# Earlier second-convolution tap chain, with matching reorders on the four compute queues of the main block

A Trainium2 kernel in raw Bass, reviewed for correctness before it was run.

## The reference

~~~python
import numpy as np
import jax
import jax.numpy as jnp
def _softmax(x, axis=-1):
    return jax.nn.softmax(x, axis=axis)
def _gelu(x):
    return jax.nn.gelu(x, approximate=True)
def _silu(x):
    return jax.nn.silu(x)
def _sigmoid(x):
    return jax.nn.sigmoid(x)
def _layernorm(x, axis=-1, eps=1e-5):
    m = jnp.mean(x, axis=axis, keepdims=True)
    v = jnp.var(x, axis=axis, keepdims=True)
    return (x - m) / jnp.sqrt(v + eps)
def _scatter_add(tgt, idx, src, axis=0):
    return tgt.at[idx].add(src)
def _segment_sum(src, seg, n):
    return jax.ops.segment_sum(src, seg, n)
kernel_name = 'mk_conv_preact_d2_conv_nchw96_4a6551'
def setup_inputs(seed: int = 0):
    np.random.seed(seed)
    _w = jnp.asarray
    def _rec_inputs():
        import jax
        import jax.numpy as jnp
        _gk = jax.random.key(seed)
        x = -4.65e-05 + 0.9999 * jax.random.normal(jax.random.fold_in(_gk, 1), (32, 96, 128, 128), jnp.float32)
        return x
    x = _rec_inputs()
    def _L0_conv_setup():
        import jax, jax.numpy as jnp
        import numpy as np
        DIM = 96
        K = 3
        STRIDE = 1
        PAD = 1
        RED = 4
        BN_EPS = 1e-05
        def _dynamic_weight(x, w1, gamma, beta, running_mean, running_var, w2, b2):
            pooled = jnp.mean(x, axis=(2, 3))
            h1 = pooled @ w1.T
            h1 = (h1 - running_mean) * jax.lax.rsqrt(running_var + BN_EPS) * gamma + beta
            h1 = jax.nn.sigmoid(h1)
            wdyn = h1 @ w2.T + b2
            return wdyn.reshape(x.shape[0], DIM, K, K)
        def _per_sample_depthwise(x, weight, bias):
            def one(xi, wi):
                out = jax.lax.conv_general_dilated(xi[None], wi[:, None], window_strides=(STRIDE, STRIDE), padding=[(PAD, PAD), (PAD, PAD)], dimension_numbers=('NCHW', 'OIHW', 'NCHW'), feature_group_count=DIM)
                return out[0]
            y = jax.vmap(one)(x, weight)
            return y + bias[None, :, None, None]
        key = jax.random.key(seed)
        ks = jax.random.split(key, 8)
        b, c, h, w = (32, DIM, 128, 128)
        cr = DIM // RED
        return {'x': jax.random.normal(ks[0], (b, c, h, w), jnp.float32), 'w1': jax.random.normal(ks[1], (cr, c), jnp.float32) * 0.1, 'gamma': jnp.ones((cr,), jnp.float32), 'beta': jnp.zeros((cr,), jnp.float32), 'running_mean': jax.random.normal(ks[2], (cr,), jnp.float32) * 0.1, 'running_var': jax.random.uniform(ks[3], (cr,), jnp.float32, 0.5, 1.5), 'w2': jax.random.normal(ks[4], (DIM * K * K, cr), jnp.float32) * 0.1, 'b2': jax.random.normal(ks[5], (DIM * K * K,), jnp.float32) * 0.1, 'bias': jnp.zeros((DIM,), jnp.float32)}
    _L0_conv_all = _L0_conv_setup()
    _L0_conv_in = {k: v for k, v in _L0_conv_all.items() if k in ('w1', 'gamma', 'beta', 'running_mean', 'running_var', 'w2', 'b2', 'bias', )}
    del _L0_conv_all
    def _L1_conv_setup():
        import jax, jax.numpy as jnp
        import numpy as np
        import math
        ALPHA = 0.65
        KSIZE = 9
        def _make_y(size):
            ii = jnp.arange(size, dtype=jnp.float32)
            coords = jnp.stack(jnp.meshgrid(ii, ii, indexing='ij'), axis=-1)
            origin = jnp.array([size // 2, size // 2], dtype=jnp.float32)
            return coords - origin
        def _diffusion_kernel(diff_metric, t=1.0):
            y = _make_y(KSIZE)
            z = jnp.einsum('cij,hwj->chwi', diff_metric, y)
            r2 = jnp.sum(z * z, axis=-1)
            alpha = ALPHA
            teff = t ** (1.0 / alpha)
            c1 = 1.0 / math.gamma(1.0 + 1.0 / alpha)
            c2 = math.sqrt(2.0 * c1)
            val = 3.0 * (-2.0 + (1.0 + 2.0 * alpha) * c2) / ((1.0 + 2.0 * alpha) * (-2.0 * c1 + 3.0 * c2))
            tg = c1 * teff
            gauss = 1.0 / (4.0 * math.pi * tg) * jnp.exp(-r2 / (4.0 * tg))
            tp = c2 * math.sqrt(teff)
            poi = math.gamma(1.5) / math.pi ** 1.5 * tp / jnp.power(tp * tp + r2, 1.5)
            return val * gauss + (1.0 - val) * poi
        key = jax.random.key(seed)
        k1, k2 = jax.random.split(key)
        x = jax.random.normal(k1, (16, 96, 224, 224), dtype=jnp.float32)
        bound = math.sqrt(0.5)
        diff_metric = jax.random.uniform(k2, (96, 2, 2), dtype=jnp.float32, minval=-bound, maxval=bound)
        return {'x': x, 'diff_metric': diff_metric}
    _L1_conv_all = _L1_conv_setup()
    _L1_conv_in = {k: v for k, v in _L1_conv_all.items() if k in ('diff_metric', )}
    del _L1_conv_all
    return {
        "x": x,
        "L0_conv_w1": _L0_conv_in["w1"],
        "L0_conv_gamma": _L0_conv_in["gamma"],
        "L0_conv_beta": _L0_conv_in["beta"],
        "L0_conv_running_mean": _L0_conv_in["running_mean"],
        "L0_conv_running_var": _L0_conv_in["running_var"],
        "L0_conv_w2": _L0_conv_in["w2"],
        "L0_conv_b2": _L0_conv_in["b2"],
        "L0_conv_bias": _L0_conv_in["bias"],
        "L1_conv_diff_metric": _L1_conv_in["diff_metric"],
    }
def reference(x, L0_conv_w1, L0_conv_gamma, L0_conv_beta, L0_conv_running_mean, L0_conv_running_var, L0_conv_w2, L0_conv_b2, L0_conv_bias, L1_conv_diff_metric):
    import jax
    import jax.numpy as jnp
    def _L0_conv_ref(x, w1, gamma, beta, running_mean, running_var, w2, b2, bias):
        import jax, jax.numpy as jnp
        import numpy as np
        DIM = 96
        K = 3
        STRIDE = 1
        PAD = 1
        RED = 4
        BN_EPS = 1e-05
        def _dynamic_weight(x, w1, gamma, beta, running_mean, running_var, w2, b2):
            pooled = jnp.mean(x, axis=(2, 3))
            h1 = pooled @ w1.T
            h1 = (h1 - running_mean) * jax.lax.rsqrt(running_var + BN_EPS) * gamma + beta
            h1 = jax.nn.sigmoid(h1)
            wdyn = h1 @ w2.T + b2
            return wdyn.reshape(x.shape[0], DIM, K, K)
        def _per_sample_depthwise(x, weight, bias):
            def one(xi, wi):
                out = jax.lax.conv_general_dilated(xi[None], wi[:, None], window_strides=(STRIDE, STRIDE), padding=[(PAD, PAD), (PAD, PAD)], dimension_numbers=('NCHW', 'OIHW', 'NCHW'), feature_group_count=DIM)
                return out[0]
            y = jax.vmap(one)(x, weight)
            return y + bias[None, :, None, None]
        weight = _dynamic_weight(x, w1, gamma, beta, running_mean, running_var, w2, b2)
        return _per_sample_depthwise(x, weight, bias)
    def _L1_conv_ref(x, diff_metric):
        import jax, jax.numpy as jnp
        import numpy as np
        import math
        ALPHA = 0.65
        KSIZE = 9
        def _make_y(size):
            ii = jnp.arange(size, dtype=jnp.float32)
            coords = jnp.stack(jnp.meshgrid(ii, ii, indexing='ij'), axis=-1)
            origin = jnp.array([size // 2, size // 2], dtype=jnp.float32)
            return coords - origin
        def _diffusion_kernel(diff_metric, t=1.0):
            y = _make_y(KSIZE)
            z = jnp.einsum('cij,hwj->chwi', diff_metric, y)
            r2 = jnp.sum(z * z, axis=-1)
            alpha = ALPHA
            teff = t ** (1.0 / alpha)
            c1 = 1.0 / math.gamma(1.0 + 1.0 / alpha)
            c2 = math.sqrt(2.0 * c1)
            val = 3.0 * (-2.0 + (1.0 + 2.0 * alpha) * c2) / ((1.0 + 2.0 * alpha) * (-2.0 * c1 + 3.0 * c2))
            tg = c1 * teff
            gauss = 1.0 / (4.0 * math.pi * tg) * jnp.exp(-r2 / (4.0 * tg))
            tp = c2 * math.sqrt(teff)
            poi = math.gamma(1.5) / math.pi ** 1.5 * tp / jnp.power(tp * tp + r2, 1.5)
            return val * gauss + (1.0 - val) * poi
        C = x.shape[1]
        kern = _diffusion_kernel(diff_metric, t=1.0)
        rhs = kern[:, None, :, :]
        return jax.lax.conv_general_dilated(x, rhs, window_strides=(1, 1), padding='SAME', dimension_numbers=('NCHW', 'OIHW', 'NCHW'), feature_group_count=C)
    def _gn(v, G=32, eps=1e-5):
        B_, C_, H_, W_ = v.shape
        g = v.reshape(B_, G, C_ // G, H_, W_)
        m = jnp.mean(g, axis=(2, 3, 4), keepdims=True)
        s = jnp.var(g, axis=(2, 3, 4), keepdims=True)
        return ((g - m) / jnp.sqrt(s + eps)).reshape(v.shape)
    def _ln_c(v, eps=1e-6):
        m = jnp.mean(v, axis=1, keepdims=True)
        s = jnp.var(v, axis=1, keepdims=True)
        return (v - m) / jnp.sqrt(s + eps)
    def _ln_t(v, eps=1e-5):
        m = jnp.mean(v, axis=-1, keepdims=True)
        s = jnp.var(v, axis=-1, keepdims=True)
        return (v - m) / jnp.sqrt(s + eps)
    def _to_tokens(v):
        B_, C_, H_, W_ = v.shape
        return v.reshape(B_, C_, H_ * W_).transpose(0, 2, 1)
    def _from_tokens(t, like):
        B_, C_, H_, W_ = like.shape
        return t.transpose(0, 2, 1).reshape(B_, C_, H_, W_)
    x = x + _L0_conv_ref(_gn(x), L0_conv_w1, L0_conv_gamma, L0_conv_beta, L0_conv_running_mean, L0_conv_running_var, L0_conv_w2, L0_conv_b2, L0_conv_bias)
    x = x + _L1_conv_ref(_gn(x), L1_conv_diff_metric)
    return x
_drawn_inputs = setup_inputs
def setup_inputs(seed=0):
    import zlib
    import numpy as np
    out = dict(_drawn_inputs(seed))
    spreads = {'L0_conv_gamma': (1.0, 0.6), 'L0_conv_beta': (0.0, 0.318), 'L0_conv_bias': (0.0, 0.1)}
    factors = {'L0_conv_w1': 200.0, 'L0_conv_running_var': 200.0, 'L0_conv_running_mean': 16.075}
    for name, (base, spread) in spreads.items():
        noise = np.random.default_rng([zlib.crc32(name.encode()), seed]).standard_normal(out[name].shape)
        drawn = base * np.exp(spread * noise) if base else spread * noise
        out[name] = jnp.asarray(drawn.astype(out[name].dtype))
    for name, factor in factors.items():
        out[name] = (out[name] * factor).astype(out[name].dtype)
    return out
~~~

## The kernel before

This version passed the check below.

~~~python
from contextlib import ExitStack
import math
import concourse.bass as bass
from concourse import mybir
F32 = mybir.dt.float32
F16 = mybir.dt.float16
ALU = mybir.AluOpType
ACT = mybir.ActivationFunctionType
AX = mybir.AxisListType
B, C, H, W = 32, 96, 128, 128
G = 32
GC = C // G
IMG = H * W
RED = C // 4
EPS = 1e-5
QB = 4
QUADS = B // QB
XB = 8
XCHUNKS = B // XB
BANK = 512
K0 = 3
P0 = -(-H // K0)
W0 = P0 * K0
K1 = 9
REACH = K1 // 2
STRIPS = 4
SR = H // STRIPS
TR, TCOL = 16, 8
HALVES = SR // TR
TILES = W // TCOL
OR, OC = TR + K1 - 1, TCOL + K1 - 1
BC = BANK // TR
BANKS = HALVES * W // BC
FILL = 4
FILLS = HALVES * TILES // FILL
NC = BC
NCHUNKS = W // NC
SUBS = SR * W // 512
PADDED = H + 2 * B
LOOP = 6
TURNS = C // LOOP
LEAD = 6
SX = 2.0 ** 8
SW = 2.0 ** 16
ALPHA = 0.65
C1 = 1.0 / math.gamma(1.0 + 1.0 / ALPHA)
C2 = math.sqrt(2.0 * C1)
VAL = 3.0 * (-2.0 + (1.0 + 2.0 * ALPHA) * C2) / ((1.0 + 2.0 * ALPHA) * (-2.0 * C1 + 3.0 * C2))
GAUSS = VAL / (4.0 * math.pi * C1)
POISSON = (1.0 - VAL) * math.gamma(1.5) / math.pi ** 1.5 * C2
CHUNKS = 4
CHUNK = IMG // CHUNKS
BN = 512
STATS = CHUNK // BN
def statistics_block(nc, ctx, t, d, sem):
    def sb(name, shape, dt=F32):
        return ctx.enter_context(nc.sbuf_tensor(name, shape, dt))
    piece = [sb(f"piece{i}", [C, CHUNK]) for i in range(CHUNKS)]
    bn = sb("bn", [C, B, CHUNKS * STATS, 6])
    mv = sb("mv", [C, B, 2])
    small = {n: sb(n, [C, B]) for n in ("gmean", "dev", "var", "vare", "sd", "rs", "t1", "t2", "pooled", "hlin", "hsig", "hm")}
    col = {n: sb(n, [C, 1]) for n in ("rve", "rsd", "rr", "c1", "c2", "bnscale")}
    group_sum = sb("group_sum", [C, C])
    w1rep = sb("w1rep", [C, C])
    bnvec = sb("bnvec", [C, 7])
    first_of_group = sb("first_of_group", [C, G])
    wide = sb("wide", [C, G, B])
    ones = sb("ones", [C, H])
    ps = ctx.enter_context(nc.psum_tensor("ps_small", [H, 512], F32))
    pwide = ctx.enter_context(nc.psum_tensor("ps_wide", [H, 2, 512], F32))
    piece_loaded = [sem(f"piece_loaded{i}") for i in range(CHUNKS)]
    piece_read = sem("piece_read")
    consts_loaded = sem("consts_loaded")
    chain = sem("vector_chain")
    psum_ready = sem("psum_ready")
    to_psum = sem("to_psum")
    ones_set = sem("ones_set")
    to_act = sem("to_act")
    act_done = sem("act_done")
    block = ctx.enter_context(nc.Block())
    @block.sync
    def _(sp):
        for dst, src in ((group_sum, d["group_sum"]), (w1rep, d["w1rep"]), (bnvec, d["bnvec"]),
                         (first_of_group, d["first_of_group"]),
                         *((t[n], d[n]) for n in ("biasb", "dm", "y0", "y1", "mask0", "mask1", "classes",
                                                  "w2rot", "average", "ident"))):
            sp.dma_start(dst[:], src).then_inc(consts_loaded, 16)
        for i in range(CHUNKS):
            sp.dma_start(piece[i][:], d["xs"][0, :, i * CHUNK:(i + 1) * CHUNK]).then_inc(piece_loaded[i], 16)
        with sp.Fori(1, B) as b:
            for i in range(CHUNKS):
                sp.wait_ge(piece_read, CHUNKS * (b - 1) + i + 1)
                sp.dma_start(piece[i][:], d["xs"][bass.ds(b, 1), :, i * CHUNK:(i + 1) * CHUNK]
                             .rearrange("a c n -> (a c) n")).then_inc(piece_loaded[i], 16)
    @block.vector
    def _(dve):
        count = [0]
        def link(ins):
            count[0] += 1
            ins.then_inc(chain, 1)
            dve.wait_ge(chain, count[0])
        with dve.Fori(0, B) as b:
            for i in range(CHUNKS):
                dve.wait_ge(piece_loaded[i], 16 * b + 16)
                for j in range(STATS):
                    ins = dve.bn_stats(bn[:, bass.ds(b, 1), i * STATS + j, :].rearrange("c a s -> c (a s)"),
                                       piece[i][:, j * BN:(j + 1) * BN])
                ins.then_inc(piece_read, 1)
        dve.wait_ge(piece_read, B * CHUNKS)
        for b in range(B):
            ins = dve.bn_aggr(mv[:, b, :], bn[:, b, :, :].rearrange("c n s -> c (n s)"))
        link(ins)
        s = small
        dve.tensor_copy(s["t1"][:], mv[:, :, 0]).then_inc(to_psum, 1)
        dve.wait_ge(psum_ready, 1)
        link(dve.tensor_scalar(s["gmean"][:], ps[0:C, 0:B], 1.0 / GC, None, ALU.mult))
        link(dve.tensor_tensor(s["dev"][:], mv[:, :, 0], s["gmean"][:], ALU.subtract))
        link(dve.tensor_tensor(s["t2"][:], s["dev"][:], s["dev"][:], ALU.mult))
        dve.tensor_tensor(s["var"][:], s["t2"][:], mv[:, :, 1], ALU.add).then_inc(to_psum, 1)
        dve.wait_ge(psum_ready, 2)
        dve.tensor_scalar(s["vare"][:], ps[0:C, B:2 * B], 1.0 / GC, EPS, ALU.mult, ALU.add).then_inc(to_act, 1)
        dve.wait_ge(act_done, 1)
        link(dve.reciprocal(s["rs"][:], s["sd"][:]))
        link(dve.tensor_tensor(s["t1"][:], s["rs"][:], s["rs"][:], ALU.mult))
        link(dve.tensor_tensor(s["t2"][:], s["t1"][:], s["vare"][:], ALU.mult))
        link(dve.tensor_scalar(s["t1"][:], s["t2"][:], -0.5, 1.5, ALU.mult, ALU.add))
        link(dve.tensor_tensor(s["hm"][:], s["rs"][:], s["t1"][:], ALU.mult))
        link(dve.tensor_copy(s["rs"][:], s["hm"][:]))
        dve.tensor_tensor(s["pooled"][:], s["dev"][:], s["rs"][:], ALU.mult).then_inc(to_psum, 1)
        dve.wait_ge(consts_loaded, 16 * 14)
        dve.tensor_scalar(col["rve"][:], bnvec[:, 3:4], EPS, None, ALU.add).then_inc(to_act, 1)
        dve.wait_ge(act_done, 2)
        link(dve.reciprocal(col["rr"][:], col["rsd"][:]))
        link(dve.tensor_tensor(col["c1"][:], col["rr"][:], col["rr"][:], ALU.mult))
        link(dve.tensor_tensor(col["c2"][:], col["c1"][:], col["rve"][:], ALU.mult))
        link(dve.tensor_scalar(col["c1"][:], col["c2"][:], -0.5, 1.5, ALU.mult, ALU.add))
        link(dve.tensor_tensor(col["c2"][:], col["rr"][:], col["c1"][:], ALU.mult))
        link(dve.tensor_tensor(col["bnscale"][:], col["c2"][:], bnvec[:, 0:1], ALU.mult))
        dve.wait_ge(psum_ready, 3)
        dve.tensor_scalar(s["hlin"][:], ps[0:C, 2 * B:3 * B], bnvec[:, 2:3], col["bnscale"][:, 0:1],
                          ALU.subtract, ALU.mult).then_inc(to_act, 1)
        dve.wait_ge(act_done, 3)
        link(dve.tensor_scalar(s["hm"][:], s["hsig"][:], bnvec[:, 4:5], bnvec[:, 5:6], ALU.mult, ALU.add))
        fog = first_of_group[:].unsqueeze(2).broadcast_to([C, G, B])
        dve.tensor_tensor(wide[:], fog, s["gmean"][:].unsqueeze(1).broadcast_to([C, G, B]), ALU.mult).then_inc(to_psum, 1)
        dve.wait_ge(psum_ready, 4)
        pw = pwide[:].rearrange("p a n -> p (a n)")
        link(dve.tensor_scalar(t["negmean"][:], pw, -1.0, None, ALU.mult))
        dve.tensor_tensor(wide[:], fog, s["rs"][:].unsqueeze(1).broadcast_to([C, G, B]), ALU.mult).then_inc(to_psum, 1)
        dve.wait_ge(psum_ready, 5)
        link(dve.tensor_tensor(t["hidden"][:], pw[0:C, :].rearrange("p (g b) -> p g b", b=B),
                               s["hm"][:].unsqueeze(1).broadcast_to([C, G, B]), ALU.mult))
        hid = t["hidden"][:].rearrange("p g b -> p (g b)")
        link(dve.tensor_scalar(hid, hid, bnvec[:, 6:7], None, ALU.add))
    @block.scalar
    def _(act):
        act.wait_ge(to_act, 1)
        nc.scalar.activation(small["sd"][:], small["vare"][:], ACT.Sqrt).then_inc(act_done, 1)
        act.wait_ge(to_act, 2)
        nc.scalar.activation(col["rsd"][:], col["rve"][:], ACT.Sqrt).then_inc(act_done, 1)
        act.wait_ge(to_act, 3)
        nc.scalar.activation(small["hsig"][:], small["hlin"][:], ACT.Sigmoid, bias=bnvec[:, 1:2]).then_inc(act_done, 1)
    @block.gpsimd
    def _(pool):
        nc.gpsimd.memset(ones[:], 1.0).then_inc(ones_set, 1)
    @block.tensor
    def _(pe):
        pe.wait_ge(consts_loaded, 16 * 14)
        pe.wait_ge(ones_set, 1)
        steps = ((group_sum, small["t1"], 0), (group_sum, small["var"], B), (w1rep, small["pooled"], 2 * B))
        for n, (lhs, rhs, at) in enumerate(steps):
            pe.wait_ge(to_psum, n + 1)
            nc.tensor.matmul(ps[0:C, at:at + B], lhs[:], rhs[:], start=True, stop=True).then_inc(psum_ready, 1)
        for n in range(2):
            pe.wait_ge(to_psum, 4 + n)
            for a in range(2):
                ins = nc.tensor.matmul(pwide[:, a, :], ones[:], wide[:].rearrange("c g b -> c (g b)")[:, a * 512:(a + 1) * 512],
                                       start=True, stop=True)
            ins.then_inc(psum_ready, 1)
def main_block(nc, ctx, t, d, sem):
    def sb(name, shape, dt=F32):
        return ctx.enter_context(nc.sbuf_tensor(name, shape, dt))
    xt = [sb(f"xt{k}", [H, XB, W]) for k in range(XCHUNKS)]
    band0 = [sb(f"band0_{i}", [H, QB * K0, W0]) for i in range(2)]
    wmix = [sb(f"wmix{i}", [C, B * K0 * K0]) for i in range(2)]
    wrow = [sb(f"wrow{i}", [H, B * K0 * K0]) for i in range(2)]
    x1row = sb("x1row", [H, B, W])
    strip = [sb(f"strip{j}", [H, SR, W]) for j in range(LOOP)]
    norm = [sb(f"norm{i}", [H, NC // TCOL, SR, TCOL]) for i in range(2)]
    tile_hi = sb("tile_hi", [H, HALVES * TILES, PADDED], F16)
    tile_lo = sb("tile_lo", [H, HALVES * TILES, PADDED], F16)
    taps_hi = [sb(f"taps_hi{i}", [H, OC, OR], F16) for i in range(2)]
    taps_lo = [sb(f"taps_lo{i}", [H, OC, OR], F16) for i in range(2)]
    zr = [sb(f"zr{i}", [H, OR]) for i in range(2)]
    zc = [sb(f"zc{i}", [H, OC]) for i in range(2)]
    za, zb, zd, ze = (sb(n, [H, OC * OR]) for n in ("za", "zb", "zd", "ze"))
    bnp = sb("bnp", [H, GC * SUBS, 6])
    n_sub = GC * SUBS
    dvp = sb("dvp", [H, n_sub, 2])
    sqp = sb("sqp", [H, n_sub, 2])
    vap = sb("vap", [H, n_sub, 2])
    col = {n: sb(n + "1", [H, 1]) for n in ("msum", "vsum", "gm", "vare", "sd", "rs", "s1", "s2", "s3")}
    scale = [sb(f"scale{i}", [H, 1]) for i in range(2)]
    offset = [sb(f"offset{i}", [H, 1]) for i in range(2)]
    def psum(name, shape):
        return ctx.enter_context(nc.psum_tensor(name, shape, F32))
    p0 = [psum(f"p0_{i}", [H, QB, W]) for i in range(2)]
    pt = [psum(f"pt{i}", [H, FILL, H]) for i in range(2)]
    p1 = [psum(f"p1_{i}", [H, BC, TR]) for i in range(2)]
    pw = psum("pw", [H, BANK])
    pst = psum("pst", [H, BANK])
    x_loaded = [sem(f"x_loaded{k}") for k in range(XCHUNKS)]
    centred = sem("centred")
    mixed = sem("mixed")
    taps0_ready = sem("taps0_ready")
    wrow_copied = sem("wrow_copied")
    band0_built = sem("band0_built")
    conv0_quad = sem("conv0_quad")
    evac0_done = sem("evac0_done")
    stripped = sem("stripped")
    bn_done = sem("bn_done")
    mean_local = sem("mean_local")
    mean_ready = sem("mean_ready")
    mean_chain = sem("mean_chain")
    var_sum = sem("var_sum")
    var_local = sem("var_local")
    var_ready = sem("var_ready")
    vare_ready = sem("vare_ready")
    sd_ready = sem("sd_ready")
    scale_chain = sem("scale_chain")
    scales_ready = sem("scales_ready")
    norm_done = sem("norm_done")
    turned = sem("turned")
    hi_done = sem("hi_done")
    lo_done = sem("lo_done")
    pads_zero = sem("pads_zero")
    r2_chain = sem("r2_chain")
    r2_ready = sem("r2_ready")
    s_ready = sem("s_ready")
    root_ready = sem("root_ready")
    taps_chain = sem("taps_chain")
    conv1_bank = sem("conv1_bank")
    evac1_done = sem("evac1_done")
    stored = [sem(f"stored{j}") for j in range(LOOP)]
    block = ctx.enter_context(nc.Block())
    def tiles_of(f):
        first = f % HALVES * TILES + f // HALVES * FILL
        return slice(first, first + FILL)
    def banks_over(f):
        return HALVES * min(f // HALVES + 2, W // BC)
    def known(v):
        return isinstance(v, int)
    class Unit:
        def __init__(self, turn, j):
            self.turn, self.j = turn + j // LOOP, j % LOOP
            self.u = LOOP * self.turn + self.j
            self.slot = self.j % 2
            self.c = self.j % GC
            self.group = LOOP // GC * self.turn + self.j // GC
            self.gslot = self.j // GC % 2
            self.real = not known(self.u) or 0 <= self.u < C
    def need(eng, s, value):
        if not known(value) or value > 0:
            eng.wait_ge(s, value)
    def units(eng, step):
        for j in range(-LEAD, LOOP):
            step(j // LOOP, j % LOOP)
        with eng.Fori(1, TURNS - 1) as turn:
            for j in range(LOOP):
                now = eng.alloc_register(f"turn_of_step{j}")
                eng.reg_mov(now, turn)
                step(eng.snap(now, min_val=1, max_val=TURNS - 2), j)
        for j in range(LOOP):
            step(TURNS - 1, j)
    @block.sync
    def _(sp):
        def load(v):
            for k in range(XCHUNKS):
                need(sp, conv0_quad, QUADS * (v.u - 1) + XB // QB * (k + 1))
                src = d["x_rows"][bass.ds(v.u, 1), :, XB * k:XB * (k + 1), :]
                sp.dma_start(xt[k][:], src.rearrange("a h b w -> h (a b) w")).then_inc(x_loaded[k], 16)
        def store(v):
            need(sp, evac1_done, BANKS * (v.u + 1))
            for q in range(STRIPS):
                dst = d["out_strips"][bass.ds(v.u, 1), q, :, :]
                sp.dma_start(dst.rearrange("a b n -> (a b) n"),
                             strip[v.j][B * q:B * (q + 1), :, :].rearrange("p r w -> p (r w)")).then_inc(stored[v.j], 16)
        def step(turn, j):
            a, o = Unit(turn, j), Unit(turn, j + 6)
            if o.real:
                load(o)
            if a.real:
                store(a)
        units(sp, step)
        for s in stored:
            sp.wait_ge(s, 16 * STRIPS * TURNS)
    @block.scalar
    def _(act):
        def centre(v, k):
            need(act, x_loaded[k], 16 * (v.u + 1))
            for b in range(XB):
                ins = nc.scalar.activation(xt[k][:, b, :], xt[k][:, b, :], ACT.Identity,
                                           bias=t["negmean"][:, bass.ds(B * v.group + XB * k + b, 1)])
            ins.then_inc(centred, 1)
        def root(v):
            need(act, vare_ready, v.group + 1)
            nc.scalar.activation(col["sd"][:], col["vare"][:], ACT.Sqrt).then_inc(sd_ready, 1)
        def normalise(v, k):
            need(act, scales_ready, v.group + 1)
            need(act, turned, FILLS * v.u + HALVES * (k - 1))
            nc.scalar.activation(norm[k % 2][:].rearrange("p i r s -> p r i s"),
                                 strip[v.j][:, :, NC * k:NC * (k + 1)].rearrange("p r (i s) -> p r i s", s=TCOL),
                                 ACT.Identity, bias=offset[v.gslot][:, 0:1],
                                 scale=scale[v.gslot][:, 0:1]).then_inc(norm_done, 1)
        def high(v, f):
            need(act, turned, FILLS * v.u + f + 1)
            need(act, conv1_bank, BANKS * (v.u - 1) + banks_over(f))
            nc.scalar.activation(tile_hi[:, tiles_of(f), B:B + H], pt[f % 2][:], ACT.Copy).then_inc(hi_done, 1)
        def tap_parts(v):
            need(act, s_ready, v.u + 1)
            nc.scalar.activation(zb[:], za[:], ACT.Sqrt).then_inc(root_ready, 1)
            need(act, taps_chain, 9 * v.u)
            nc.scalar.activation(ze[:], zd[:], ACT.Exp, scale=-1.0 / (4.0 * C1)).then_inc(root_ready, 1)
        def step(turn, j):
            a, n, w, o = Unit(turn, j), Unit(turn, j + 1), Unit(turn, j + 5), Unit(turn, j + 6)
            if a.real:
                high(a, 4)
                high(a, 5)
            if w.real:
                centre(w, 2)
            if a.real:
                high(a, 6)
                high(a, 7)
            if w.real:
                centre(w, 3)
            if n.real:
                if j % GC == GC - 1:
                    root(n)
                tap_parts(n)
                normalise(n, 0)
                normalise(n, 1)
                high(n, 0)
                high(n, 1)
            if o.real:
                centre(o, 0)
            if n.real:
                normalise(n, 2)
                high(n, 2)
                high(n, 3)
            if o.real:
                centre(o, 1)
            if n.real:
                normalise(n, 3)
        units(act, step)
    @block.gpsimd
    def _(pool):
        def mix(v):
            need(pool, taps0_ready, v.u - 1)
            shape = [C, B, K0 * K0]
            w2c = t["w2rot"][:, bass.ds(K0 * K0 * v.u, K0 * K0)]
            hid = t["hidden"][:].rearrange("k g b -> k (g b)")[:, bass.ds(B * v.group, B)]
            nc.gpsimd.tensor_tensor(wmix[v.slot][:].rearrange("k (b r) -> k b r", b=B),
                                    w2c.unsqueeze(1).broadcast_to(shape),
                                    hid.unsqueeze(2).broadcast_to(shape), ALU.mult).then_inc(mixed, 1)
        def band(v, q):
            need(pool, wrow_copied, v.u + 1)
            need(pool, conv0_quad, QUADS * v.u + q - 1)
            n = QB * K0
            shape = [H, n, P0, K0]
            taps = wrow[v.slot][:, q * n * K0:(q + 1) * n * K0].rearrange("p (n j) -> p n j", j=K0)
            nc.gpsimd.tensor_tensor(band0[q % 2][:].rearrange("p n (a j) -> p n a j", j=K0),
                                    t["mask0"][:].rearrange("p (a j) -> p a j", j=K0).unsqueeze(1).broadcast_to(shape),
                                    taps.unsqueeze(2).broadcast_to(shape), ALU.mult).then_inc(band0_built, 1)
        def distance(v):
            base = 6 * v.u
            full = [H, OC, OR]
            def entry(i, n):
                return t["dm"][:, bass.ds(4 * v.u + i, 1)].broadcast_to([H, n])
            need(pool, r2_ready, v.u)
            for i in range(2):
                nc.gpsimd.tensor_tensor(zr[i][:], entry(2 * i, OR), t["y0"][:], ALU.mult)
                ins = nc.gpsimd.tensor_tensor(zc[i][:], entry(2 * i + 1, OC), t["y1"][:], ALU.mult)
                ins.then_inc(r2_chain, 1)
            need(pool, taps_chain, 9 * v.u)
            for i, z in enumerate((za, zd)):
                need(pool, r2_chain, base + 2 + i)
                nc.gpsimd.tensor_tensor(z[:].rearrange("p (x y) -> p x y", x=OC), zr[i][:].unsqueeze(1).broadcast_to(full),
                                        zc[i][:].unsqueeze(2).broadcast_to(full), ALU.add).then_inc(r2_chain, 1)
            for i, z in enumerate((za, zd)):
                need(pool, r2_chain, base + 3 + i)
                nc.gpsimd.tensor_tensor(z[:], z[:], z[:], ALU.mult).then_inc(r2_chain, 1)
            need(pool, r2_chain, base + 6)
            nc.gpsimd.tensor_tensor(zd[:], za[:], zd[:], ALU.add).then_inc(r2_ready, 1)
        def step(turn, j):
            n, w, o = Unit(turn, j + 1), Unit(turn, j + 5), Unit(turn, j + 6)
            for q in range(QUADS):
                if w.real:
                    band(w, q)
                if q == 1 and n.real:
                    distance(n)
                if q == 2 and o.real:
                    mix(o)
        units(pool, step)
    @block.vector
    def _(dve):
        def copy_wrow(v):
            need(dve, taps0_ready, v.u + 1)
            need(dve, band0_built, QUADS * (v.u - 1))
            dve.tensor_copy(wrow[v.slot][:], pw[:, 0:B * K0 * K0]).then_inc(wrow_copied, 1)
        def evac0(v, q):
            need(dve, conv0_quad, QUADS * v.u + q + 1)
            if q == 0:
                need(dve, stripped, XCHUNKS * v.u)
            mean = t["negmean"][:, bass.ds(B * v.group + QB * q, QB)].unsqueeze(2).broadcast_to([H, QB, W])
            dve.scalar_tensor_tensor(x1row[:, QB * q:QB * (q + 1), :], p0[q % 2][:], t["biasb"][:, bass.ds(v.u, 1)],
                                     mean, ALU.add, ALU.subtract).then_inc(evac0_done, 1)
        def turn_rows(v, i):
            if i == 0:
                need(dve, evac0_done, QUADS * (v.u + 1))
                need(dve, stored[v.j], 16 * STRIPS * v.turn)
            cols = slice(W // XCHUNKS * i, W // XCHUNKS * (i + 1))
            dve.transpose(strip[v.j][:, :, cols].rearrange("p r w -> p w r"),
                          x1row[:, :, cols].rearrange("p b w -> p w b")).then_inc(stripped, 1)
        def stats(v, i):
            if i == 0:
                need(dve, stripped, XCHUNKS * (v.u + 1))
                if v.c == 0:
                    need(dve, var_local, v.group)
            rows = SR // SUBS
            dve.bn_stats(bnp[:, SUBS * v.c + i, :], strip[v.j][:, rows * i:rows * (i + 1), :]
                         .rearrange("p r w -> p (r w)")).then_inc(bn_done, 1)
        def local_mean(v):
            need(dve, bn_done, SUBS * GC * (v.group + 1))
            need(dve, mean_ready, v.group)
            dve.tensor_reduce(col["msum"][:], bnp[:, :, 1:6:3], AX.XY, ALU.add).then_inc(mean_local, 1)
        def local_var(v):
            base = 3 * v.group
            need(dve, mean_ready, v.group + 1)
            need(dve, scales_ready, v.group)
            dve.tensor_copy(col["gm"][:], pst[:, 0:1]).then_inc(mean_chain, 1)
            need(dve, mean_chain, base + 1)
            dve.tensor_scalar(dvp[:], bnp[:, :, 1:6:3], col["gm"][:, 0:1], None, ALU.subtract).then_inc(mean_chain, 1)
            need(dve, mean_chain, base + 2)
            dve.tensor_tensor(sqp[:], dvp[:], dvp[:], ALU.mult).then_inc(mean_chain, 1)
            need(dve, mean_chain, base + 3)
            dve.scalar_tensor_tensor(vap[:], bnp[:, :, 2:6:3], 2.0 / BANK, sqp[:], ALU.mult, ALU.add).then_inc(var_sum, 1)
            need(dve, var_sum, v.group + 1)
            dve.tensor_reduce(col["vsum"][:], vap[:], AX.XY, ALU.add).then_inc(var_local, 1)
        def scales(v, part):
            base = 5 * v.group
            if part == 0:
                need(dve, var_ready, v.group + 1)
                dve.tensor_scalar(col["vare"][:], pst[:, 1:2], EPS, None, ALU.add).then_inc(vare_ready, 1)
                return
            need(dve, vare_ready, v.group + 1)
            need(dve, sd_ready, v.group + 1)
            dve.reciprocal(col["rs"][:], col["sd"][:]).then_inc(scale_chain, 1)
            need(dve, scale_chain, base + 1)
            dve.tensor_tensor(col["s1"][:], col["rs"][:], col["rs"][:], ALU.mult).then_inc(scale_chain, 1)
            need(dve, scale_chain, base + 2)
            dve.tensor_tensor(col["s2"][:], col["s1"][:], col["vare"][:], ALU.mult).then_inc(scale_chain, 1)
            need(dve, scale_chain, base + 3)
            dve.tensor_scalar(col["s3"][:], col["s2"][:], -0.5 * SX, 1.5 * SX, ALU.mult, ALU.add).then_inc(scale_chain, 1)
            need(dve, scale_chain, base + 4)
            need(dve, norm_done, NCHUNKS * GC * (v.group - 1))
            dve.tensor_tensor(scale[v.gslot][:], col["rs"][:], col["s3"][:], ALU.mult).then_inc(scale_chain, 1)
            need(dve, scale_chain, base + 5)
            dve.scalar_tensor_tensor(offset[v.gslot][:], col["gm"][:], -1.0, scale[v.gslot][:], ALU.mult,
                                     ALU.mult).then_inc(scales_ready, 1)
        def low(v, f):
            need(dve, hi_done, FILLS * v.u + f + 1)
            need(dve, conv1_bank, BANKS * (v.u - 1) + banks_over(f))
            dve.tensor_tensor(tile_lo[:, tiles_of(f), B:B + H], pt[f % 2][:], tile_hi[:, tiles_of(f), B:B + H],
                              ALU.subtract).then_inc(lo_done, 1)
        def tap_sum(v):
            need(dve, r2_ready, v.u + 1)
            dve.tensor_scalar(za[:], zd[:], C2 * C2, None, ALU.add).then_inc(s_ready, 1)
        def taps1(v, first, last):
            base = 9 * v.u
            taps_h = taps_hi[v.slot][:].rearrange("p x y -> p (x y)")
            taps_l = taps_lo[v.slot][:].rearrange("p x y -> p (x y)")
            steps = (
                lambda: dve.reciprocal(zd[:], zb[:]),
                lambda: dve.tensor_tensor(zd[:], zd[:], za[:], ALU.mult),
                lambda: dve.tensor_tensor(zb[:], zb[:], zd[:], ALU.add),
                lambda: dve.tensor_tensor(zb[:], zb[:], za[:], ALU.mult),
                lambda: dve.reciprocal(zd[:], zb[:]),
                lambda: dve.scalar_tensor_tensor(ze[:], ze[:], GAUSS / (2.0 * POISSON), zd[:], ALU.mult, ALU.add),
                lambda: dve.scalar_tensor_tensor(zb[:], ze[:], 2.0 * POISSON * SW, t["mask1"][:], ALU.mult, ALU.mult),
                lambda: dve.tensor_copy(taps_h, zb[:]),
                lambda: dve.tensor_tensor(taps_l, zb[:], taps_h, ALU.subtract),
            )
            for k in range(first, last):
                if k == 0:
                    need(dve, root_ready, 2 * v.u + 2)
                need(dve, taps_chain, base + k)
                steps[k]().then_inc(taps_chain, 1)
        def evac1(v, i):
            need(dve, conv1_bank, BANKS * v.u + i + 1)
            w, h = divmod(i, HALVES)
            part = strip[v.j][:, TR * h:TR * (h + 1), BC * w:BC * (w + 1)]
            dve.scalar_tensor_tensor(part, p1[i % 2][:].rearrange("p c r -> p r c"), 1.0 / (SX * SW), part,
                                     ALU.mult, ALU.add).then_inc(evac1_done, 1)
        for z in (tile_hi, tile_lo):
            dve.memset(z[:, :, 0:B], 0.0)
            ins = dve.memset(z[:, :, B + H:PADDED], 0.0)
        ins.then_inc(pads_zero, 1)
        stats_by = (0, 0, 0, 2, 4, 5, 6, 7, 8)
        taps1_by = (0, 0, 0, 0, 1, 4, 5, 7, 9)
        def step(turn, j):
            a, n, m = Unit(turn, j), Unit(turn, j + 1), Unit(turn, j + 4)
            w, o = Unit(turn, j + 5), Unit(turn, j + 6)
            scaling = j % GC == GC - 1 and n.real
            if scaling:
                local_mean(n)
            if a.real:
                low(a, 4)
                low(a, 5)
            if m.real:
                turn_rows(m, 0)
                turn_rows(m, 1)
            if a.real:
                evac1(a, 0)
            if m.real:
                turn_rows(m, 2)
                turn_rows(m, 3)
            for i in range(BANKS):
                if i == 1 and a.real:
                    low(a, 6)
                    low(a, 7)
                if i == 2 and n.real:
                    tap_sum(n)
                if i == 3 and scaling:
                    scales(n, 1)
                if i > 0 and a.real:
                    evac1(a, i)
                if w.real:
                    evac0(w, i)
                if i == 0 and scaling:
                    local_var(n)
                if i == 1 and scaling:
                    scales(n, 0)
                if i == 4 and n.real:
                    low(n, 0)
                    low(n, 1)
                if i == 5 and o.real:
                    copy_wrow(o)
                if i == 6 and n.real:
                    low(n, 2)
                    low(n, 3)
                if m.real:
                    for k in range(stats_by[i], stats_by[i + 1]):
                        stats(m, k)
                if n.real:
                    taps1(n, taps1_by[i], taps1_by[i + 1])
        units(dve, step)
    @block.tensor
    def _(pe):
        def taps0(v):
            need(pe, mixed, v.u + 1)
            need(pe, wrow_copied, v.u)
            nc.tensor.matmul(pw[:, 0:B * K0 * K0], t["classes"][:], wmix[v.slot][:], start=True, stop=True).then_inc(taps0_ready, 1)
        def conv0(v, q):
            need(pe, centred, XCHUNKS * v.u + q // 2 + 1)
            need(pe, band0_built, QUADS * v.u + q + 1)
            need(pe, evac0_done, QUADS * v.u + q - 1)
            for b in range(QB):
                image = xt[QB * q // XB][:, (QB * q + b) % XB, :]
                for k, dx in enumerate((1, 0, 2)):
                    a, e = max(0, 1 - dx), W - max(0, dx - 1)
                    ins = nc.tensor.matmul(p0[q % 2][:, b, a:e], band0[q % 2][:, b * K0 + dx, 0:H],
                                           image[:, a + dx - 1:e + dx - 1], start=k == 0, stop=k == 2)
            ins.then_inc(conv0_quad, 1)
        def turn(v, f):
            need(pe, norm_done, NCHUNKS * v.u + f // 2 + 1)
            need(pe, lo_done, FILLS * v.u + f - 1)
            for i in range(FILL):
                tile = norm[f // 2 % 2][:, i, TR * (f % 2):TR * (f % 2 + 1), :].rearrange("p r s -> p (r s)")
                ins = nc.tensor.transpose(pt[f % 2][:, i, :], tile, t["ident"][:])
            ins.then_inc(turned, 1)
        def conv1(v, i):
            need(pe, evac1_done, BANKS * v.u + i - 1)
            w, h = divmod(i, HALVES)
            fills = FILLS * v.u + min(HALVES * (w + 2), FILLS)
            need(pe, hi_done, fills)
            need(pe, lo_done, fills)
            need(pe, taps_chain, 9 * (v.u + 1))
            out = p1[i % 2]
            sources = ((h, 0, 0, TR, REACH), (1 - h, h - 1, 0, REACH, OR - REACH), (1 - h, h, TR - REACH, TR, 0))
            left = BC * w
            whole = range(left // TCOL, (left + BC) // TCOL)
            tiles = [k for k in (*whole, whole[0] - 1, whole[-1] + 1) if 0 <= k < TILES]
            work = []
            for k in tiles:
                a = max(left, TCOL * k - REACH)
                e = min(left + BC, TCOL * k + TCOL + REACH)
                s = a - (TCOL * k - REACH)
                for half, shift, r0, r1, tap in sources:
                    data = slice(B + B * shift, B + B * shift + H)
                    dst = out[:, a - left:e - left, r0:r1]
                    hi, lo = (z[:, half * TILES + k, data] for z in (tile_hi, tile_lo))
                    th, tl = (z[v.slot][:, s:s + e - a, tap:tap + r1 - r0] for z in (taps_hi, taps_lo))
                    work += [(dst, hi, th), (dst, hi, tl), (dst, lo, th)]
            for n, (dst, data, taps) in enumerate(work):
                ins = nc.tensor.matmul(dst, data, taps, start=n == 0, stop=n == len(work) - 1, skip_group_check=True)
            ins.then_inc(conv1_bank, 1)
        def mean(v):
            need(pe, mean_local, v.group + 1)
            nc.tensor.matmul(pst[:, 0:1], t["average"][:], col["msum"][:], start=True, stop=True).then_inc(mean_ready, 1)
        def var(v):
            need(pe, var_local, v.group + 1)
            nc.tensor.matmul(pst[:, 1:2], t["average"][:], col["vsum"][:], start=True, stop=True).then_inc(var_ready, 1)
        pe.wait_ge(pads_zero, 1)
        def step(turn_, j):
            a, n, w, o = Unit(turn_, j), Unit(turn_, j + 1), Unit(turn_, j + 5), Unit(turn_, j + 6)
            scaling = j % GC == GC - 1 and n.real
            if a.real:
                turn(a, 4)
                turn(a, 5)
            for i in range(BANKS):
                if a.real:
                    conv1(a, i)
                if i == 0 and scaling:
                    mean(n)
                if i == 1 and scaling:
                    var(n)
                if w.real:
                    conv0(w, i)
                if i == 0 and a.real:
                    turn(a, 6)
                    turn(a, 7)
                if i == 4 and o.real:
                    taps0(o)
                if i in (4, 6) and n.real:
                    turn(n, i - 4)
                    turn(n, i - 3)
        units(pe, step)
def build(nc, d):
    with ExitStack() as ctx:
        def sem(name):
            return ctx.enter_context(nc.semaphore(name))
        def sb(name, shape, dt=F32):
            return ctx.enter_context(nc.sbuf_tensor(name, shape, dt))
        d["xs"] = d["x"].rearrange("b c h w -> b c (h w)")
        d["x_rows"] = d["x"].rearrange("b c h w -> c h b w")
        d["out_strips"] = d["out"].rearrange("b c (q r) w -> c q b (r w)", q=STRIPS)
        t = {
            "negmean": sb("negmean", [H, G * B]),
            "hidden": sb("hidden", [C, G, B]),
            "w2rot": sb("w2rot", [C, C * K0 * K0]),
            "mask0": sb("mask0", [H, W0]),
            "mask1": sb("mask1", [H, OC * OR]),
            "classes": sb("classes", [C, H]),
            "average": sb("average", [H, H]),
            "ident": sb("ident", [H, H]),
            "biasb": sb("biasb", [H, C]),
            "dm": sb("dm", [H, C * 4]),
            "y0": sb("y0", [H, OR]),
            "y1": sb("y1", [H, OC]),
        }
        with ExitStack() as inner:
            statistics_block(nc, inner, t, d, sem)
        with ExitStack() as inner:
            main_block(nc, inner, t, d, sem)
def constants():
    import numpy as np
    p = np.arange(H)
    c = np.arange(C)
    k = c % 32
    out = {
        "group_sum": (c[:, None] // GC == c[None, :] // GC).astype(np.float32),
        "first_of_group": (c[:, None] == GC * np.arange(G)[None, :]).astype(np.float32),
        "classes": (c[:, None] // 32 == p[None, :] % K0).astype(np.float32),
    }
    h = np.arange(W0)
    out["mask0"] = ((abs(h[None, :] - p[:, None]) <= K0 // 2) & (h[None, :] < H)).astype(np.float32)
    out["average"] = ((p[:, None] % B == p[None, :] % B) / (STRIPS * 2 * GC * SUBS)).astype(np.float32)
    out["ident"] = np.eye(H, dtype=np.float32)
    y0 = p[:, None] // TCOL - np.arange(OR)[None, :] + REACH
    y1 = p[:, None] % TCOL - np.arange(OC)[None, :] + REACH
    out["y0"], out["y1"] = y0.astype(np.float32), y1.astype(np.float32)
    inside = (abs(y1)[:, :, None] <= REACH) & (abs(y0)[:, None, :] <= REACH)
    out["mask1"] = inside.reshape(H, OC * OR).astype(np.float32)
    out["ones_k"] = np.stack([k < RED, k == RED, k == RED + 1], 1).astype(np.float32)
    return out
def kernel(x, L0_conv_w1, L0_conv_gamma, L0_conv_beta, L0_conv_running_mean, L0_conv_running_var,
           L0_conv_w2, L0_conv_b2, L0_conv_bias, L1_conv_diff_metric):
    import numpy as np
    import concourse.bacc as bacc
    from concourse.bass_utils import run_bass_kernel_spmd as run
    f = np.float32
    con = constants()
    w1rep = np.zeros((C, K0, 32), f)
    w1rep[:, :, 0:RED] = np.asarray(L0_conv_w1).T[:, None, :]
    vec = np.zeros((K0, 32, 7), f)
    vec[:, :, 3] = 1.0
    for n, v in enumerate((L0_conv_gamma, L0_conv_beta, L0_conv_running_mean, L0_conv_running_var)):
        vec[:, 0:RED, n] = np.asarray(v)[None, :]
    vec[:, :, 4:7] = con.pop("ones_k").reshape(K0, 32, 3)
    w2 = np.asarray(L0_conv_w2).reshape(C, K0, K0, RED)
    b2 = np.asarray(L0_conv_b2).reshape(C, K0, K0)
    w2rot = np.zeros((K0, 32, C, K0, K0), f)
    for r in range(K0):
        for j in range(K0):
            dy = (r - j + 1) % K0
            w2rot[r, 0:RED, :, :, j] = w2[:, dy, :, :].transpose(2, 0, 1)
            w2rot[r, RED, :, :, j] = b2[:, dy, :]
            if dy == 1:
                w2rot[r, RED + 1, :, 1, j] = 1.0
    arrays = {
        "x": np.ascontiguousarray(x),
        "w1rep": w1rep.reshape(C, C),
        "bnvec": vec.reshape(C, 7),
        "w2rot": w2rot.reshape(C, C * K0 * K0),
        "biasb": np.broadcast_to(np.asarray(L0_conv_bias), (H, C)).copy(),
        "dm": np.broadcast_to(np.asarray(L1_conv_diff_metric).reshape(C, 4), (H, C, 4)).reshape(H, 4 * C).copy(),
        **con,
    }
    nc = bacc.Bacc("TRN2", target_bir_lowering=False, num_devices=1)
    d = {n: nc.dram_tensor(f"in_{n}_dram", a.shape, mybir.dt.from_np(a.dtype), kind="ExternalInput").ap()
         for n, a in arrays.items()}
    d["out"] = nc.dram_tensor("out_0_dram", (B, C, H, W), F32, kind="ExternalOutput").ap()
    build(nc, d)
    r = run(nc, [{f"in_{n}_dram": a for n, a in arrays.items()}], core_ids=[0])
    return r.results[0]["out_0_dram"]
~~~

## The change

The change starts the computation of the second convolution's taps earlier in each pipeline step, so the chain ends before the step's last bank. GpSimd computes the squared distances after its first band and the mix after its second. VectorE takes the tap sum one bank earlier and spreads the nine tap steps over banks 2 to 6, and ScalarE issues the square root and exponential before the last centring. The variance matmul and the `vare` step of the group scale move slightly later, so that conv0 of the same bank goes first.

~~~diff
--- before.py
+++ after.py
@@ -330,14 +330,15 @@
                 centre(w, 2)
             if a.real:
                 high(a, 6)
                 high(a, 7)
+            if n.real:
+                tap_parts(n)
             if w.real:
                 centre(w, 3)
             if n.real:
                 if j % GC == GC - 1:
                     root(n)
-                tap_parts(n)
                 normalise(n, 0)
                 normalise(n, 1)
                 high(n, 0)
                 high(n, 1)
@@ -395,11 +396,11 @@
             n, w, o = Unit(turn, j + 1), Unit(turn, j + 5), Unit(turn, j + 6)
             for q in range(QUADS):
                 if w.real:
                     band(w, q)
-                if q == 1 and n.real:
+                if q == 0 and n.real:
                     distance(n)
-                if q == 2 and o.real:
+                if q == 1 and o.real:
                     mix(o)
         units(pool, step)
     @block.vector
     def _(dve):
@@ -505,9 +506,9 @@
             dve.memset(z[:, :, 0:B], 0.0)
             ins = dve.memset(z[:, :, B + H:PADDED], 0.0)
         ins.then_inc(pads_zero, 1)
         stats_by = (0, 0, 0, 2, 4, 5, 6, 7, 8)
-        taps1_by = (0, 0, 0, 0, 1, 4, 5, 7, 9)
+        taps1_by = (0, 0, 0, 1, 4, 5, 7, 9, 9)
         def step(turn, j):
             a, n, m = Unit(turn, j), Unit(turn, j + 1), Unit(turn, j + 4)
             w, o = Unit(turn, j + 5), Unit(turn, j + 6)
             scaling = j % GC == GC - 1 and n.real
@@ -527,9 +528,9 @@
             for i in range(BANKS):
                 if i == 1 and a.real:
                     low(a, 6)
                     low(a, 7)
-                if i == 2 and n.real:
+                if i == 1 and n.real:
                     tap_sum(n)
                 if i == 3 and scaling:
                     scales(n, 1)
                 if i > 0 and a.real:
@@ -537,9 +538,9 @@
                 if w.real:
                     evac0(w, i)
                 if i == 0 and scaling:
                     local_var(n)
-                if i == 1 and scaling:
+                if i == 2 and scaling:
                     scales(n, 0)
                 if i == 4 and n.real:
                     low(n, 0)
                     low(n, 1)
@@ -621,12 +622,12 @@
                 if a.real:
                     conv1(a, i)
                 if i == 0 and scaling:
                     mean(n)
+                if w.real:
+                    conv0(w, i)
                 if i == 1 and scaling:
                     var(n)
-                if w.real:
-                    conv0(w, i)
                 if i == 0 and a.real:
                     turn(a, 6)
                     turn(a, 7)
                 if i == 4 and o.real:
~~~

## The check

The check is the build for the chip, then a run in the instruction-level simulator with its race detector on. The run must end, and the outputs must be finite and agree with the reference within bounds. The ways it can end:

A. it passes
B. a data race: two accesses to the same memory (SBUF, PSUM or DRAM) that nothing orders, a PSUM bank conflict among them
C. a semaphore race: a wait that different increments can meet, or an increment or clear that is not ordered with a wait and can change what the wait sees
D. deadlock or hang: instructions wait on each other for ever, whether the build finds the cycle, the simulator stops, or the run times out
E. NaN or inf turns up in an output or on the way
F. wrong values: finite, but they differ from the reference by more than the check allows
G. a read of memory that was never written or still holds another tile's data, or an access out of bounds
H. the build refuses the kernel: no space, an operand or instruction that the hardware rules do not allow, or a check of the builder such as low-precision accumulation
I. the chip stops the program with an error

## The review, before the run

Only program order changes. No wait value, increment, shape or operand differs. The questions are whether some queue order now closes a cycle, and whether an old order silently protected a buffer. In a step, a=j, n=j+1, m=j+4, w=j+5, o=j+6.

**Deadlock, ScalarE against VectorE (least trusted).**
- `tap_parts(n)` now precedes `centre(w, 3)` and `root(n)`. It waits for `s_ready >= n+1`, which comes from `tap_sum(n)` at i=1.
- Ahead of that on VectorE stand `local_mean(n)`, `low(a,4..7)`, `turn_rows(m,0..3)`, `evac1(a,0)`, `evac0(w,0)` and `local_var(n)`.
- The lows need `high(a,4..7)`, all ahead of `tap_parts` on ScalarE.
- `evac0(w,0)` needs `centre(w,0)` from the previous step and `band(w,0)`, which precedes `distance(n)`.
- `local_var` needs `mean(n)`, issued right after `conv1(a,0)`. None of these needs `centre(w,3)`.
- `centre(w,3)` is first needed by conv0(w,6), where `q // 2 + 1` is 4.

**Scaling steps.**
- `var(n)` now follows conv0(w,1), which needs `band(w,1)`, now behind `distance(n)`.
- `distance(n)` waits for `taps_chain >= 9n`, completed in VectorE's previous step, so it depends on nothing in this step beyond `band(w,0)`.
- VectorE then runs `scales(n,0)` at i=2, `taps1` step 0 at i=2 and `scales(n,1)` at i=3.
- ScalarE runs `tap_parts`, `centre(w,3)`, `root`. The two orders agree.
- `normalise(n,0)` waits for scales(n,1), and PE needs it only at `turn(n,0)`, i=4.

**GpSimd.**
- `mix(o)` waits for `taps0_ready >= o-1`, meaning taps0(o-2), issued two steps back. That protects the two `wmix` slots.
- `taps0(o)` stays at i=4 and its `mixed` count arrives earlier.
- `band` keeps `conv0_quad >= 8w+q-1`, so the `band0` pair is safe.

**za, zb, zd, ze (single copies).**
- `distance` writes za and zd only after `taps_chain >= 9n`. Step 0 of the previous unit waited for `root_ready`, so ScalarE's reads are covered too.
- The Sqrt write to zb follows `s_ready`, which follows `r2_ready`, which follows that same taps_chain wait.
- The Exp write to ze has its own `need(act, taps_chain, 9 * v.u)`.
- zr and zc are guarded by `need(pool, r2_ready, v.u)`.

**taps_hi, taps_lo.**
- Steps 7 and 8 move from i=7 to i=6 and write slot n%2, last read by conv1(a-1).
- `evac1(a,0)` already waited for `conv1_bank >= 8a+1`, so every conv1(a-1) bank is finished. conv1(a) reads the other slot. Units 0 and 1 have no earlier reader.

**Counts.**
- `taps1_by` has nine entries and yields (0,1), (1,4), (4,5), (5,7), (7,9), then empty. That is nine increments a unit, matching `9 * v.u`.
- `root_ready` gains 2 and `r2_chain` 6 per unit, as before.
- `centred` is still issued per unit as 0, 1, 2, 3, so `4w + q//2 + 1` still names the right chunk. The issue orders of `hi_done` and `norm_done` are unchanged.

**PSUM.**
- The eight banks are p0, pt and p1 (two each), pw and pst.
- In pst, `var` waits for `var_local`, after the `gm` copy. The next `mean` waits for a `mean_local` issued after the `scales` read, whose completion VectorE has itself observed through `vare_ready`.
- pt is read by `low` only after `hi_done`, and rewritten only after `lo_done`.

**bnp.** stats(m) of the next group starts at i=2, after local_var at i=0, and waits for `var_local`.

**Prologue and epilogue.** At j=-1, n=0 is real and a is not; the same chain holds with the zero-valued waits skipped. At the end w and o vanish first. `distance(n)` then runs without bands, `tap_sum` still finds it, and j=5 of the last turn has no real n and so no scaling.

**Numerics, space.** Formulas, dtypes and allocations are untouched. ScalarE interleaves Sqrt and Exp differently, which costs table loads only. Slightly different register live ranges are a small build risk.

A 0.92, B 0.02, C 0.01, D 0.03, E 0.003, F 0.007, G 0.003, H 0.005, I 0.002

Forecast: A

## The result

The version passed the check.

## An earlier try

An earlier version of this change failed with a data race:

~~~text
RaceCondition: Single-core race (core 0)
WRITE(zd) without proper synchronization with prior op READ(zd) which is Activation instruction #157, but this WRITE is only synchronized with Activation instructions through #156.
Prior Instruction I-1267 : ACT Activation out=[dt.float32@ze_set:[[384, 128], [1, 384]]] in=[dt.float32@zd_set:[[384, 128], [1, 384]], 0, -0.3415686711180031, 0] func=ActivationFunctionType.Exp  update:S[root_ready]++1
Current Instruction I-5402 : DVE Reciprocal wait:S[root_ready]>=1 out=[dt.float32@zd_set:[[384, 128], [1, 384]]] in=[dt.float32@zb_set:[[384, 128], [1, 384]]]  update:S[taps_chain]++1
~~~

From that version to this one:

~~~diff
--- before.py
+++ after.py
@@ -492,8 +492,8 @@
                 lambda: dve.tensor_tensor(taps_l, zb[:], taps_h, ALU.subtract),
             )
             for k in range(first, last):
-                if k in (0, 5):
-                    need(dve, root_ready, 2 * v.u + 1 + k // 5)
+                if k == 0:
+                    need(dve, root_ready, 2 * v.u + 2)
                 need(dve, taps_chain, base + k)
                 steps[k]().then_inc(taps_chain, 1)
         def evac1(v, i):
~~~

## Which parts matter

Each of these was run through the same check:

- the change without its part at lines 334 to 334 (from `if w.real:`) of the kernel before: deadlocked ("DeadlockException: Deadlock detected! / simulate(): machine quiescent with 35 timeline(s) still parked — deadlock: /   core 0 I-1277: parked on SemWait { wait: SyncWait { sync_type: semaphore, id: 134, ant_name: Some("scales_ready"), wait_mode: sem_ge_imm, wait_value: Some(1), wait_reg: None }, receive_overhead_ns: 8 }")
- the change without its part at lines 339 to 339 (from `tap_parts(n)`) of the kernel before: failed with a data race ("RaceCondition: Single-core race (core 0) / WRITE(zb) without proper synchronization with prior op READ(zb) which is DVE instruction #1178, but this WRITE is only synchronized with DVE instructions through #1175. / Prior Instruction I-5473 : DVE Reciprocal wait:S[root_ready]>=2 out=[dt.float32@zd_set:[[384, 128], [1, 384]]] in=[dt.float32@zb_set:[[384, 128], [1, 384]]]  update:S[taps_chain]++1")
- the change without its part at lines 399 to 401 (from `if q == 1 and n.real:`) of the kernel before: passed the check

## Why

The version holds because the new order still gives every wait a producer that is reached, and because the waits on the scratch buffers `za`, `zb`, `zd` and `ze` keep their full values.

**`zd` inside one unit.** ScalarE's Exp reads `zd`: `nc.scalar.activation(ze[:], zd[:], ACT.Exp, ...)`. VectorE's tap step 0 overwrites it: `dve.reciprocal(zd[:], zb[:])`. `tap_parts` increments `root_ready` twice per unit, first after Sqrt and then after Exp. Step 0 waits for `2 * v.u + 2`, so both are finished.

The earlier try waited in step 0 for `2 * v.u + 1 + k // 5`, which is 1 for unit 0. That covers Sqrt only. The tool reported the Reciprocal's write of `zd` against the Exp's read, synchronized through Activation #156 while the read is #157. Waiting for `2 * v.u + 2` already in step 0, in place of the split wait at steps 0 and 5, is the only difference between that try and this passing version.

**`zb` and the single call of `tap_parts`.** The Sqrt write of `zb` is ordered after the previous unit's readers through `s_ready`, `r2_ready` and `need(pool, taps_chain, 9 * v.u)`. It is not ordered after the same unit's step 0, so it may run only once per unit.

With the old call left in as well, `tap_parts(n)` runs twice, and the second Sqrt again waits only for `s_ready`. The run reported a write of `zb` against the Reciprocal that waits for `root_ready>=2`, which is unit 0 (2·0+2).

The writer was synchronized through DVE #1175 and the Reciprocal is #1178. In the code, `scales(n, 0)` at i=2 is followed by two `stats` and then step 0. A gap of three fits a writer ordered by `root(n)`'s wait on `vare_ready`, if waits are not numbered. The report as printed does not show the writing instruction.

**The tap chain ahead of `scales(n, 1)`.** On ScalarE the scaling step runs `tap_parts(n)`, `centre(w, 3)`, `root(n)`, `normalise(n, 0)`. On VectorE it runs `tap_sum(n)` at i=1, `scales(n, 0)` and then tap step 0 at i=2, and `scales(n, 1)` at i=3. Each wait between these two queues has its producer ahead of it on the other engine.

With the new call left out, `tap_parts` is never issued. ScalarE goes through `root(n)` and then waits in `normalise(n, 0)` for `scales_ready`. VectorE stands at tap step 0, waiting for a `root_ready` that nothing increments, with `scales(n, 1)` still behind it. ScalarE therefore waits for VectorE, and VectorE waits for a missing producer. The printed park, `scales_ready` with value 1, fits group 0. VectorE's own park is not printed and is read from the code.

**Position after `high(a, 7)`.** At i=1 VectorE runs `low(a, 6)` and `low(a, 7)` before `tap_sum(n)`, and they wait for `hi_done`. If `tap_parts(n)` stood ahead of `high(a, 6)`, ScalarE would wait for `s_ready` while VectorE waited for `hi_done`. That slip was not run.

**GpSimd.** With `distance` left at q == 1 and `mix` at q == 2, the check still passed. That move is not needed for correctness with the rest of the change in place.

**Not settled.** The moves of `tap_sum`, `taps1_by`, `scales(n, 0)`, `conv0` and `var` were not run separately. No timing is shown, so whether the kernel became faster is open.

## On a chip

The pass does not show speed, nor what the new interleaving of Sqrt, Identity, Copy and Exp on ScalarE costs. The Trainium skill's "ScalarE: Activation LUTs" page says that Exp and Sqrt lie in different table sets, costs about 2.7 µs per switch, and says both are table fits that are not exact to fp32. Whether the simulator models those fits is not shown.

## The review in hindsight

The forecast was right. The deciding step was tracing both queues around the moved `tap_parts(n)`: "None of these needs `centre(w,3)`", followed by the scaling step, where "The two orders agree." The run without the new call deadlocks with a park on `scales_ready`, which fits ScalarE at this place; that run drops the call altogether, so it does not test a wrong order.

One real gap remains in the section on za, zb, zd and ze. The review covers the write of `zd` by `distance` against the previous unit ("Step 0 of the previous unit waited for `root_ready`, so ScalarE's reads are covered too"). It never works out step 0's own write of `zd` against the Exp of the same unit.

That pair is exactly what failed in the earlier try. Its guard is the `+ 2` in `need(dve, root_ready, 2 * v.u + 2)`, set against two increments per `tap_parts`. The review counted that `root_ready` "gains 2", but did not say which access the second increment protects. That wait and the two increments are the same as in the version that passed, so the conclusion held here.

## What to carry to other kernels

When one semaphore counts several steps of another engine, check each wait against the last of those steps that reads or writes the buffer about to be overwritten, not only against the one whose result is consumed. When a call moves within an engine's queue, check that it is issued exactly once per unit: issued twice it raced here, and issued never it deadlocked. In both cases follow the other engine's order line by line, because a stuck wait there can show up as a park on a different semaphore.
